# A change to a kernel

A Trainium2 kernel in raw Bass. Each change is traced through the code before it is run; then its result is given, and at the end why.

## The inputs

From the reference program:

~~~python
kernel_name = 'mk_vit_tower_d1_tok_img768_r4_b78b77'
~~~

The reference program's inputs, by name, type and shape:

~~~text
x: float32 [64, 12, 224, 224]
L0_tok_channel_weights: float32 [12, 192]
L0_attn_Wqkv_w: float32 [192, 576]
L0_attn_Wqkv_b: float32 [576]
L0_attn_sel_w: float32 [192, 2]
L0_attn_sel_b: float32 [2]
L0_attn_out_w: float32 [192, 192]
L0_attn_out_b: float32 [192]
L0_attn_temperature: float32 [1]
L0_ffn_in_weight: float32 [768, 192]
L0_ffn_in_bias: float32 [768]
L0_ffn_out_weight: float32 [768, 192]
~~~

## The kernel

This version passes the check below. Parts that the changes do not touch are left out, as marked.

~~~python
import numpy as np
import concourse.bass as bass
from concourse import mybir
from contextlib import ExitStack
B, C, IMG, PATCH, D, HEADS, HID = 64, 12, 224, 16, 192, 12, 768
N = IMG // PATCH
T = N * N
HD = D // HEADS
KSEL = int(np.ceil(np.sqrt(T)))
GB = 4
NG = B // GB
BC = GB * C
SLOTS = GB * KSEL
HALF = T // 2
# ... lines 15 to 20 left out
PF = BC + 1
# ... lines 22 to 27 left out
DH = D // 2
HP = HEADS // 2
ROWS = 2 * SLOTS
# ... lines 31 to 33 left out
HT = HID // 128
# ... lines 35 to 37 left out
OT = GB * FP
QR = 4
QB = QR * IMG
NQ = GB * C * IMG // QR // 128
TQ = 3
XT = NQ // TQ
# ... lines 44 to 51 stand in the diff
EPS = 1e-5
NEG = -10000.0
COLS = {}
_at = 0
for _name, _n in [("ident", 128), ("same", BC), ("bm2", SLOTS), ("bmzy", SLOTS), ("bmt", GB),
# ... lines 57 to 89 left out
class Steps:
    def __init__(self, sem, names):
        self.sem, self.names = sem, names.split()
    def at(self, group, name):
        return group * len(self.names) + (self.names.index(name) + 1)
def program(nc, x, cw, wqkv, bqkv, selw, selb, ow, ob, temp, w1t, b1, w2, consts, e48, e13r, out):
    f32, bf16, i32 = mybir.dt.float32, mybir.dt.bfloat16, mybir.dt.int32
    ALU, ACT, AX = mybir.AluOpType, mybir.ActivationFunctionType, mybir.AxisListType
# ... lines 98 to 102 left out
    with ExitStack() as ctx:
        def sb(name, shape, dt=f32):
            return ctx.enter_context(nc.sbuf_tensor(name, shape, dt))
        def ps(name):
            return ctx.enter_context(nc.psum_tensor(name, [128, 512], f32))
        def sem(name):
            return ctx.enter_context(nc.semaphore(name))
        K = sb("K", [128, NCOLS])
        def kc(name, rows=128):
            a, b = COLS[name]
            return K[0:rows, a:b]
# ... lines 114 to 119 left out
        W2 = sb("W2", [128, HT, D])
# ... lines 121 to 129 left out
        X = [sb(f"X{k}", [128, TQ * QB // (2 if k in ADDED else 1)]) for k in range(XT)]
        R = sb("R", [128, 2, NQ * N])
        Praw = sb("Praw", [BC, 2, NQ * 128 * N // BC])
        Pt = sb("Pt", [BC, 2, T])
        P = [sb(f"P{i}", [PF, T]) for i in range(2)]
        FM = [sb(f"FM{i}", [KM, T]) for i in range(2)]
        prod = sb("prod", [HALF, 2, BC])
        sc = {n: sb(n, [HALF, 2 * GB]) for n in ("var", "lr", "L", "t1", "t2", "s2", "den", "rden")}
        n1, n2, nC = ({n: sb(n + k, [rows, cols]) for n in ("x", "y", "h", "a", "b")}
# ... lines 139 to 146 left out
        v26, d1, d2 = (sb(n, [HALF, 4 * GB, W1]) for n in ("v26", "d1", "d2"))
        SP = sb("SP", [HALF, 4 * GB, PAIRS, W1], bf16)
# ... lines 149 to 159 left out
        idx = [sb(f"idx{i}", [SLOTS, 1], i32) for i in range(4)]
        res = sb("res", [SLOTS, D])
        h1, xh = sb("h1", [PROWS, D]), sb("xh", [PROWS, D])
        bst, mv = sb("bst", [PROWS, 6]), sb("mv", [PROWS, 2])
        XH = sb("XH", [DH + 1, 2, ROWS])
# ... lines 165 to 172 stand in the diff
        MqT = Sm[:, :, :].rearrange("p j t -> p (j t)")[0:HD, 0:HEADS * ZR].rearrange("p (h c) -> p h c", h=HEADS)
        MkT = ET[:, :, :].rearrange("p j t -> p (j t)")[0:HD, 0:HEADS * ZR].rearrange("p (h c) -> p h c", h=HEADS)
        MvT = obuf[1][:, :, :].rearrange("p j t -> p (j t)")[0:HD, 0:HEADS * ZR].rearrange("p (h c) -> p h c", h=HEADS)
        psF, psA, psC = ps("psF"), ps("psA"), ps("psC")
        psO = [ps("psO0"), ps("psO1")]
        psS = ctx.enter_context(nc.psum_tensor("psS", [128, 3, 512], f32))
        w_cw, w_sel = sem("channel_weights_loaded"), sem("selection_weights_loaded")
        w_ffn, w_att, w_out = sem("ffn_weights_loaded"), sem("attention_weights_loaded"), sem("second_layer_loaded")
        x_in = [sem(f"x_loaded{k}") for k in range(XT)]
# ... lines 182 to 201 stand in the diff
        act_G = Steps(sem("act_queries"), "rs")
        dve_G = Steps(sem("dve_queries"), "zy rm dm ix ds bs ub0 ub1")
        pe_S = Steps(sem("pe_attention"), "sc et g at")
        dve_S = Steps(sem("dve_attention"), "mx nm ri g0 g1 h1")
        act_S = Steps(sem("act_attention"), "e0 e1 e2 e3 e4 e5 n0 n1 n2 n3 n4 n5 t0 t1 t2")
        pe_C = Steps(sem("pe_chosen_ffn"), "xt fa fb f2")
        dve_C = Steps(sem("dve_chosen_ffn"), "bs ba ve xh os0 os1")
        act_C = Steps(sem("act_chosen_ffn"), "XH ga gb")
        ffn = " ".join(f"n{k}" for k in range(NF1))
        outs = " ".join(f"o{k}" for k in range(FT))
        pe_F1 = Steps(sem("pe_ffn1"), ffn)
        act_F1 = Steps(sem("act_gelu"), ffn)
        pe_F2 = Steps(sem("pe_ffn2"), outs)
# ... lines 215 to 221 stand in the diff
        def periods(engine, body, first, rounds):
            for p in range(first):
                body(0, p)
            with engine.Fori(0, rounds) as i:
# ... lines 226 to 229 left out
        def by_itself(engine):
            engine.sem_inc(passed, 1)
        def active(g):
            return not isinstance(g, int) or 0 <= g < NG
        def exists(g):
            return not isinstance(g, int) or g >= 0
        def follows(g):
            return not isinstance(g, int) or g < NG
        def landed(group, par):
            return (group - par) * 8 + 16
        def tile_in(g, k):
            return xg[bass.ds(g, 1), :, k * TQ * QB:(k + 1) * TQ * QB]
        def half_rows(g, k, h):
            return tile_in(g, k).rearrange("o p (q r w) -> (o p) q r w", q=TQ, r=2)[:, :, h, :]
# ... lines 244 to 260 stand in the diff
            f = F[u % 2]
            return (f[:, :, PR:FR].rearrange("p k (b c) -> p k b c", b=GB),
                    f[:, :, FR + BC:FC].rearrange("p k (b c) -> p k b c", b=GB))
        def kb(t):
            return t.rearrange("p (k b) -> p k b", k=2)
        def by_c(t):
            return kb(t).unsqueeze(3).broadcast_to([HALF, 2, GB, C])
        def loaded(g):
            return (g + 1) * 16
        def by_tile(t):
# ... lines 271 to 285 stand in the diff
            periods(nc.sync, body, 3, 3)
            for r in range(2):
                sp.wait_ge(sums_out[r], landed(NG - 4 + r, r))
                sp.wait_ge(y_out[r], landed(NG - 2 + r, r))
                sp.wait_ge(scat[r], landed(NG - 2 + r, r))
# ... lines 291 to 319 stand in the diff
                pool.wait_ge(y_out[e], landed(g, e))
# ... lines 321 to 357 stand in the diff
                if part == "v":
                    pool.wait_ge(pool_R2.sem, pool_R2.at(g, "y2"))
                    pool.tensor_tensor(v[:, 1, :, :, 0:C], p, by_c(sc["t1"][:, :]), ALU.mult).then_inc(pool_K.sem, 1)
                    pool.tensor_copy(v[:, 1, :, :, C], aux[:, :, :, 0]).then_inc(pool_K.sem, 1)
                    pool.wait_ge(pool_K.sem, pool_K.at(g, "by1"))
                    pool.tensor_tensor(v[:, 0, :, :, 0:C], v[:, 1, :, :, 0:C], by_c(n2["y"][:, :]), ALU.mult).then_inc(pool_K.sem, 1)
                elif part == "d1":
                    pool.wait_ge(act_K.sem, act_K.at(g, "H"))
                    pool.tensor_tensor(d1[:, :, :], v26[:, :, :], SP[:, :, 0, :], ALU.subtract).then_inc(pool_K.sem, 1)
                else:
                    pool.wait_ge(act_K.sem, act_K.at(g, "M"))
                    pool.tensor_tensor(d2[:, :, :], d1[:, :, :], SP[:, :, 3, :], ALU.subtract).then_inc(pool_K.sem, 1)
            plan = ("c:s:5 X:3:1 P:s:2 H:5:1 A:var2:2 K:v:2 K:d1:2 K:d2:2 H:0:0").split()
            def body(i, k):
# ... lines 372 to 402 stand in the diff
            def bias_first(k):
                return slice(0, DH + 1) if k == 0 else slice(0, DH)
            def weights():
                pe.wait_ge(w_cw, NW_CW * 16)
                pe.wait_ge(dve_W.sem, dve_W.at(0, "wcs"))
# ... lines 408 to 410 left out
                pe.wait_ge(dve_W.sem, dve_W.at(0, "wcr"))
# ... lines 412 to 414 left out
                pe.wait_ge(dve_W.sem, dve_W.at(0, "ws"))
# ... lines 416 to 424 left out
                for n in range(2):
                    for k in range(2):
                        mm = pe.matmul((psF, psC)[n][0:SK, 0:HID // 2], WST[bias_first(k), k, :],
                                       W1T[bias_first(k), k, n * HID // 2:(n + 1) * HID // 2], start=(k == 0), stop=(k == 1))
# ... lines 429 to 447 stand in the diff
                    mm = pe.matmul((psO[0] if h < HP else psO[1])[0:ZR, (h % HP) * ZR:(h % HP) * ZR + ZR],
                                   MqT[:, h, :], MkT[:, h, :], start=True, stop=True)
                mm.then_inc(pe_W.sem, 1)
                for h in range(HEADS):
                    j = h % HP
                    r = ZR * (h // HP)
                    mm = pe.matmul(psS[r:r + ZR, j // 2, (j % 2) * D:(j % 2) * D + D], MvT[:, h, :], Wo[:, h, :],
                                   start=True, stop=True)
                mm.then_inc(pe_W.sem, 1)
# ... lines 457 to 463 stand in the diff
                        mm = pe.matmul(psA[0:HALF, k * TMC:(k + 1) * TMC], P[r][:, k * HALF:(k + 1) * HALF], TMR[:, :],
                                       start=True, stop=True)
                elif name == "zt":
                    pe.wait_ge(dve_A.sem, dve_A.at(g, "z"))
                    by_itself(pe)
                    for k in range(2):
                        mm = pe.transpose(psA[0:ZR, k * HALF:(k + 1) * HALF], F[r][:, k, 0:ZR], kc("ident")[0:HALF, 0:HALF])
                elif name == "sl":
                    pe.wait_ge(dve_A.sem, dve_A.at(g, "sel"))
                    pe.wait_ge(act_K.sem, act_K.at(g, "k2"))
                    for k in range(2):
                        mm = pe.transpose(psA[0:GB, k * HALF:(k + 1) * HALF], TS[:, k, 1:1 + GB], kc("ident")[0:HALF, 0:HALF])
                else:
                    pe.wait_ge(dve_A.sem, dve_A.at(g, "sr"))
                    for k in range(2):
                        mm = pe.matmul(psA[0:HALF, 400 + k * GB:400 + (k + 1) * GB], srow[:, k * HALF:(k + 1) * HALF],
                                       kc("ident")[0:GB, 0:GB], start=True, stop=True)
                mm.then_inc(pe_A.sem, 1)
            def step_K(g, u, name):
# ... lines 483 to 486 left out
                to = psA[:, :].bitcast(bf16)
# ... lines 488 to 529 left out
                    pe.wait_ge(act_S.sem, act_S.at(g, "t2"))
# ... lines 531 to 544 left out
            def step_C(q, name):
# ... lines 546 to 551 left out
                elif name in ("fa", "fb"):
                    pe.wait_ge(act_C.sem, act_C.at(q, "XH" if name == "fa" else "ga"))
# ... lines 554 to 557 left out
                else:
                    pe.wait_ge(act_C.sem, act_C.at(q, "gb"))
                    for h in range(HT):
                        mm = pe.matmul(psC[0:PROWS, 0:D], actS[:, h, 0:PROWS], W2[:, h, :], start=(h == 0), stop=(h == HT - 1))
                mm.then_inc(pe_C.sem, 1)
            def step_F1(g, u, n):
                if n == 0:
# ... lines 565 to 570 stand in the diff
                          Stk1[u % 2][:, (n % 2) * (GT // 2):(n % 2 + 1) * (GT // 2)], start=True, stop=True).then_inc(pe_F1.sem, 1)
            def step_F2(g, u, i, m):
                to = psO[(i + u) % 2][0:OT, 0:D]
                if m == 0:
                    if i == 0 and isinstance(g, int) and g == 0:
                        pe.wait_ge(w_out, 16)
# ... lines 577 to 591 left out
            def body(i, k):
                for what in plan:
                    stage, step, lag = what.split(":")
# ... lines 595 to 613 left out
            pe.wait_ge(act_W.sem, act_W.at(0, "b2"))
            periods(nc.tensor, body, 6, 2)
        @block.scalar
        def _(act):
            def weights():
                act.dma_start(K[:, :], consts).then_inc(w_cw, 16)
                act.wait_ge(dve_W.sem, dve_W.at(0, "ws0"))
# ... lines 621 to 625 left out
                act.dma_start(WST[DH:DH + 1, 0, :], e13r).then_inc(w_cw, 16)
                act.dma_start(WT4[DH:DH + 1, 0, :], e48).then_inc(w_cw, 16)
# ... lines 628 to 637 stand in the diff
                act.dma_start(OB[:, :], ob.to_broadcast([ZR, D])).then_inc(w_att, 16)
            def first_group():
                act.wait_ge(pe_W.sem, pe_W.at(0, "m1"))
# ... lines 641 to 650 stand in the diff
                    for k in range(2):
# ... lines 652 to 659 stand in the diff
                                         .rearrange("p (h c) -> p h c", h=HP), ACT.Copy, scale=float(HD) ** -0.5)
                ins.then_inc(act_W.sem, 1)
# ... lines 662 to 666 left out
                ins.then_inc(act_W.sem, 1)
            def step_A(g, u, name):
                if name == "e":
                    act.wait_ge(dve_A.sem, dve_A.at(g, "D0"))
                    act.activation(Ex2[:, :, :], Dm[:, :, :], ACT.Exp).then_inc(act_A.sem, 1)
                else:
                    act.wait_ge(pe_A.sem, pe_A.at(g, "zt"))
                    if exists(g - 2):
                        act.wait_ge(pe_S.sem, pe_S.at(g - 2, "sc"))
                    act.activation(FM[u % 2][0:ZR, :], psA[0:ZR, 0:T], ACT.Copy).then_inc(act_A.sem, 1)
            def step_K(g, u, name):
                if name in "HML":
                    act.wait_ge(pool_K.sem, pool_K.at(g, {"H": "w", "M": "d1", "L": "d2"}[name]))
                    if name == "H" and exists(g - 1):
                        act.wait_ge(pe_K.sem, pe_K.at(g - 1, "tr2"))
                    src, n0, n1 = {"H": (v26, 0, 3), "M": (d1, 3, 6), "L": (d2, 6, 8)}[name]
                    act.activation(SP[:, :, n0:n1, :], src[:, :, :].unsqueeze(2).broadcast_to([HALF, 4 * GB, n1 - n0, W1]),
                                   ACT.Copy).then_inc(act_K.sem, 1)
                elif name == "k1":
# ... lines 686 to 688 left out
                    act.activation(by_tile(Stk1[u % 2]), tokens_by_tile(psA[:, :].bitcast(bf16)[0:SK, 0:GT]), ACT.Copy).then_inc(act_K.sem, 1)
                else:
                    act.wait_ge(pe_K.sem, pe_K.at(g, "tr2"))
# ... lines 692 to 701 stand in the diff
                    act.wait_ge(dve_L, XT * g + XT)
# ... lines 703 to 710 stand in the diff
                act.activation(res[:, :], psS[0:SLOTS, 0, D:2 * D], ACT.Copy).then_inc(act_G.sem, 1)
            def step_S(g, u, name):
# ... lines 713 to 727 left out
            def step_C(q, name):
# ... lines 729 to 733 left out
                else:
                    act.wait_ge(pe_C.sem, pe_C.at(q, "fa" if name == "ga" else "fb"))
                    h0, h1_ = (0, HA) if name == "ga" else (HA, HT)
                    act.activation(actS[:, h0:h1_, :].rearrange("p h (e s) -> p h e s", e=2)[:, :, :, 0:SLOTS],
                                   psC[:, 0:(h1_ - h0) * ROWS].rearrange("p (h e s) -> p h e s", e=2, s=SLOTS),
                                   ACT.Gelu).then_inc(act_C.sem, 1)
            def step_F1(g, u, n):
# ... lines 741 to 748 stand in the diff
                act.wait_ge(pe_F2.sem, pe_F2.at(g, f"o{i}"))
                if i == 0 and exists(g - 2):
                    act.wait_ge(y_out[u % 2], landed(g - 2, u % 2))
                act.activation(obuf[u % 2][:, i, :], psO[(i + u) % 2][0:OT, 0:D], ACT.Copy).then_inc(act_F2.sem, 1)
# ... lines 753 to 759 left out
            def body(i, k):
                for what in plan:
                    stage, step, lag = what.split(":")
# ... lines 763 to 778 left out
        def _(dve):
            def weights_zeroed():
# ... lines 781 to 784 left out
                dve.memset(actS[:, :, :], 0.0).then_inc(dve_W.sem, 1)
            def weights_first():
# ... lines 787 to 795 left out
                dve.tensor_scalar(UB[ZR:KM, :, :, :], kc("ident")[ZR:KM, ZR:KM].unsqueeze(1).unsqueeze(1)
                                  .broadcast_to([SLOTS, HP, 2, SLOTS]), NEG, None, ALU.mult)
                dve.memset(v26[:, :, C], 1.0)
                dve.tensor_copy(TS[:, :, 0], kc("tpos", HALF))
# ... lines 800 to 805 stand in the diff
                dve.wait_ge(dve_W.sem, dve_W.at(0, "ms2"))
                dve.tensor_scalar(WcS[:, :], WS[:, :], mean_s[:, 0:1], None, ALU.subtract).then_inc(dve_W.sem, 1)
                dve.wait_ge(dve_W.sem, dve_W.at(0, "wcs"))
                dve.tensor_scalar(WS[:, :], WcS[:, :], kc("e13", SK), None, ALU.add).then_inc(dve_W.sem, 1)
                dve.tensor_reduce(mean_r[:, :], WR[:, :], AX.X, ALU.add).then_inc(dve_W.sem, 1)
                dve.wait_ge(dve_W.sem, dve_W.at(0, "mr"))
                dve.tensor_scalar(mean_r[:, :], mean_r[:, :], 1.0 / D, None, ALU.mult).then_inc(dve_W.sem, 1)
                dve.wait_ge(dve_W.sem, dve_W.at(0, "mr2"))
                dve.tensor_scalar(WcR[:, :], WR[:, :], mean_r[:, 0:1], None, ALU.subtract).then_inc(dve_W.sem, 1)
                dve.wait_ge(dve_W.sem, dve_W.at(0, "wcr"))
                dve.tensor_copy(BW[0:ZR, :], WcR[0:ZR, :]).then_inc(dve_W.sem, 1)
                dve.tensor_copy(BW[PR:FR, :], WR[PR:FR, :]).then_inc(dve_W.sem, 1)
            def weights_moments():
                dve.wait_ge(pe_W.sem, pe_W.at(0, "ws"))
                dve.tensor_copy(WT4[0:DH, :, :], psA[0:DH, 0:2 * FR].rearrange("p (k c) -> p k c", k=2)).then_inc(dve_W.sem, 1)
                dve.tensor_copy(WST[0:DH, :, :], psC[0:DH, 0:2 * SK].rearrange("p (k c) -> p k c", k=2)).then_inc(dve_W.sem, 1)
            def weights_tokens():
                dve.wait_ge(pe_W.sem, pe_W.at(0, "c"))
                dve.memset(TMR[:, :], 0.0).then_inc(dve_W.sem, 1)
                dve.wait_ge(dve_W.sem, dve_W.at(0, "cf"))
                dve.scalar_tensor_tensor(out=TMR[0:BC, BC:2 * BC], in0=psO[0][0:BC, 0:BC], scalar=1.0 / D, in1=kc("same", BC),
                                         op0=ALU.mult, op1=ALU.mult).then_inc(dve_W.sem, 1)
                dve.wait_ge(pe_W.sem, pe_W.at(0, "sel"))
                dve.tensor_copy(sel_raw[:, :], psO[1][0:ZR, 0:2]).then_inc(dve_W.sem, 1)
                dve.wait_ge(dve_W.sem, dve_W.at(0, "raw"))
                dve.tensor_tensor(sel_d[:, :], sel_raw[:, 1:2], sel_raw[:, 0:1], ALU.subtract).then_inc(dve_W.sem, 1)
                dve.wait_ge(dve_W.sem, dve_W.at(0, "sd"))
                dve.wait_ge(w_sel, NW_SEL * 16)
                dve.reciprocal(temp_sb[:, :], temp_sb[:, :]).then_inc(dve_W.sem, 1)
                dve.wait_ge(dve_W.sem, dve_W.at(0, "sd2"))
                dve.tensor_tensor(selM2[:, 0:1], sel_d[:, :], temp_sb[:, :], ALU.mult).then_inc(dve_W.sem, 1)
                dve.wait_ge(dve_W.sem, dve_W.at(0, "s1"))
                dve.tensor_copy(TMR[0:BC, 0:BC], kc("ident")[0:BC, 0:BC]).then_inc(dve_W.sem, 1)
                aux = TMR[:, 2 * BC:TMC].rearrange("p (b c) -> p b c", c=AUX)
                dve.tensor_copy(aux[:, :, 2], kc("f0", PF)[:, 0:GB]).then_inc(dve_W.sem, 1)
                dve.tensor_scalar(aux[0:BC, :, 0], kc("bsel", BC), mean_r[0:BC, 0:1], None, ALU.mult).then_inc(dve_W.sem, 1)
                dve.tensor_scalar(aux[0:BC, :, 1], kc("bsel", BC), selM2[0:BC, 0:1], None, ALU.mult).then_inc(dve_W.sem, 1)
                dve.wait_ge(dve_W.sem, dve_W.at(0, "tz"))
                dve.tensor_scalar(aux[:, :, 2], aux[:, :, 2], selM2[0:PF, 0:1], None, ALU.mult).then_inc(dve_W.sem, 1)
# ... lines 845 to 848 left out
            def weights_parts(t):
                f, to, n = {"M": (M1f, M1S, HID), "R": (WS, RS, D)}[t]
                part, rest = M1h[:, 0:n], M1r[:, 0:n]
                dve.wait_ge(act_W.sem, act_W.at(0, "m1"))
# ... lines 853 to 855 left out
                dve.tensor_scalar(to[:, :], part, kc("mh", SK), None, ALU.mult).then_inc(dve_W.sem, 1)
# ... lines 857 to 860 left out
                dve.scalar_tensor_tensor(out=to[:, :], in0=part, scalar=kc("mm", SK), in1=to[:, :],
                                           op0=ALU.mult, op1=ALU.add).then_inc(dve_W.sem, 1)
                dve.wait_ge(dve_W.sem, dve_W.at(0, "am" + t))
                dve.tensor_copy(part, rest).then_inc(dve_W.sem, 1)
                dve.wait_ge(dve_W.sem, dve_W.at(0, "l" + t))
                dve.scalar_tensor_tensor(out=to[:, :], in0=part, scalar=kc("ml", SK), in1=to[:, :],
# ... lines 867 to 882 stand in the diff
                dve.tensor_scalar(t["h"][:, :], t["x"][:, :], -0.5, None, ALU.mult).then_inc(steps.sem, 1)
                dve.tensor_scalar(t["y"][:, :].bitcast(i32), t["x"][:, :].bitcast(i32), -0.5, float(0x5F3759DF),
                                  ALU.mult, ALU.add).then_inc(steps.sem, 1)
                for k in range(3):
                    dve.wait_ge(steps.sem, steps.at(g, f"y{k - 1}" if k else "g"))
                    dve.tensor_tensor(t["a"][:, :], t["y"][:, :], t["y"][:, :], ALU.mult).then_inc(steps.sem, 1)
                    dve.wait_ge(steps.sem, steps.at(g, f"a{k}"))
                    dve.tensor_tensor(t["b"][:, :], t["a"][:, :], t["h"][:, :], ALU.mult).then_inc(steps.sem, 1)
                    dve.wait_ge(steps.sem, steps.at(g, f"b{k}"))
                    dve.scalar_tensor_tensor(out=t["y"][:, :], in0=t["b"][:, :], scalar=1.5, in1=t["y"][:, :],
                                             op0=ALU.add, op1=ALU.mult).then_inc(steps.sem, 1)
                dve.wait_ge(steps.sem, steps.at(g, "y2"))
# ... lines 895 to 899 left out
                    dve.wait_ge(pe_A.sem, pe_A.at(g, "tm"))
# ... lines 901 to 907 left out
                        dve.wait_ge(pool_K.sem, pool_K.at(g - 1, "s2"))
                    dve.tensor_reduce(sc["var"][:, :], prod[:, :, :].rearrange("p k (b c) -> p (k b) c", c=C), AX.X, ALU.add).then_inc(dve_A.sem, 1)
                    dve.wait_ge(dve_A.sem, dve_A.at(g, "var"))
# ... lines 911 to 945 left out
                    dve.wait_ge(dve_A.sem, dve_A.at(g, "mr2"))
                    dve.tensor_scalar(mask[:, :], sl2[:, 0:T], 0.0, None, ALU.is_lt).then_inc(dve_A.sem, 1)
                    dve.wait_ge(dve_A.sem, dve_A.at(g, "mk"))
                    dve.tensor_tensor_scan(cum[:, :], kc("ones", GB), mask[:, :], 0.0, ALU.mult, ALU.add).then_inc(dve_A.sem, 1)
# ... lines 950 to 964 left out
                        dve.wait_ge(pe_S.sem, pe_S.at(g - 2, "sc"))
# ... lines 966 to 982 left out
                    dve.wait_ge(pe_S.sem, pe_S.at(g, "sc"))
# ... lines 984 to 1001 left out
                    dve.wait_ge(pe_S.sem, pe_S.at(g, "at"))
# ... lines 1003 to 1005 left out
            def stage_C(q, g, part):
                if part == "xh":
# ... lines 1008 to 1013 left out
                    dve.tensor_scalar(nC["x"][:, :], mv[:, 1:2], EPS, None, ALU.add).then_inc(dve_C.sem, 1)
                    dve.wait_ge(dve_C.sem, dve_C.at(q, "ve"))
                    rsqrt(q, dve_RC, nC)
                    dve.tensor_scalar(xh[:, :], h1[:, :], mv[:, 0:1], nC["y"][:, 0:1], ALU.subtract, ALU.mult).then_inc(dve_C.sem, 1)
                else:
                    dve.wait_ge(pe_C.sem, pe_C.at(q, "f2"))
                    for e in range(2):
                        if exists(g - 3 + e):
# ... lines 1022 to 1048 stand in the diff
                for what in plan:
                    stage, step, lag = what.split(":")
                    g, u = 4 * i + k - int(lag), (k - int(lag)) % 4
                    if not active(g):
# ... lines 1053 to 1058 left out
                    elif stage == "S":
                        if step == "g" and isinstance(g, int) and g == 0:
                            weights_bias()
                        stage_S(g, u, step, pair_of(i, k, lag))
                    elif stage == "C":
                        if u % 2:
# ... lines 1065 to 1070 stand in the diff
NW_CW = 1 + PAIRS + 2 * GB + 2
NW_SEL = 3
# ... lines 1073 to 1094 left out
~~~

## The check

Each version is built for the chip and then run in the instruction-level simulator with its race detector on. The run must end, and the outputs must be finite and agree with the reference within bounds. A version can fail by a data race, a semaphore race, a deadlock, NaN or inf, wrong values, a read of memory that it has not written, or a refusal by the build. The simulator fills memory that was never written with NaN and refuses most reads of bytes that still belong to an earlier tile. The race detector takes semaphore waits and drains, with what follows from them, as order. Queue order serves between TensorE's matmuls and transposes, except in the row-tile case below; on another engine it does not order a compute instruction's write after an earlier compute instruction's read, whatever the distance. It also counts as data races, when nothing orders them, two engines on one PSUM bank and 32-partition quadrant, reads included; two matmuls from different row tiles of one tiling mode into one bank and quadrant; and two Pool instructions in which different Q7 cores both read or both write the same 16 partitions, the cores being counted from each operand's start partition. A wait on an engine's compute instruction covers its earlier compute instructions. Most reads of SBUF or PSUM bytes last written under another tensor's name are refused, padding included.

## Change 1, to the kernel above

~~~diff
--- before.py
+++ after.py
@@ -44,8 +44,7 @@
 NT = NG * XT
 ADDED = (3,)
 HALVED = (0, 5)
-FIRST = (3, 0, 1, 2, 4, 5, 6)
-MOVED = 10
+EARLY = (0, 2, 4, 5)
 END = NG + 5
 MM = HT + 1
 NF1 = 2 * HT
@@ -165,8 +164,11 @@
         actS = sb("actS", [128, HT, 2 * ODD])
         OS = [sb(f"OS{i}", [SLOTS, D]) for i in range(2)]
         obuf = [sb(f"obuf{i}", [OT, FT, D]) for i in range(2)]
+        warm = sb("warm", [1, 1])
+        pick = actS[:, :, :].rearrange("p h s -> p (h s)")[:, 0:8 * (BC + 2)].rearrange("p (k m) -> p k m", k=8)
         spare = [t[:, :, :].rearrange("p h t -> p (h t)") for t in act_sb]
         M1f, M1r = (spare[0][0:SK, n * HID:(n + 1) * HID] for n in (0, 1))
+        X3 = spare[0][:, 2 * HID + HID // 2:2 * HID + HID // 2 + TQ * QB]
         M1h = spare[0][0:SK, 2 * HID:2 * HID + HID // 2].bitcast(bf16)
         Wqkv = spare[1][0:DH + 1, 0:6 * D].rearrange("p (k n) -> p k n", k=2)
         Wo = spare[1][0:HD, 6 * D:(6 + HEADS) * D].rearrange("p (h e) -> p h e", h=HEADS)
@@ -182,20 +184,22 @@
         x_added = {k: sem(f"x_halves_added{k}") for k in ADDED}
         x_halved = {k: sem(f"x_halved{k}") for k in HALVED}
         sums_out = [sem(f"sums_stored{k}") for k in range(2)]
-        sums_moved = [sem(f"sums_moved{k}") for k in range(2)]
         sums_back = [sem(f"sums_loaded{k}") for k in range(2)]
         y_out = [sem(f"out_stored{k}") for k in range(2)]
         scat = [sem(f"chosen_stored{k}") for k in range(2)]
         passed = sem("waits_passed")
         dve_L = sem("dve_summed_x")
+        early = {k: sem(f"first_group_halved{k}") for k in EARLY}
+        x_whole = sem("first_group_tile_loaded")
+        pe_P, dve_P = sem("sums_spread"), sem("spread_sums_added")
         pool_P = Steps(sem("pool_token_sums"), "q01 q23 p")
         pe_A = Steps(sem("pe_tokens"), "tm zt sl st")
         dve_A = Steps(sem("dve_tokens"), "cp pr var ve z lr L D1 D0 den rden sel m8a mr1 m8b fx mr2 mk cs sr S S2")
         act_A = Steps(sem("act_tokens"), "fm e")
         newton = "h g " + " ".join(f"{n}{k}" for k in range(3) for n in "aby")
         dve_R1, dve_RC = (Steps(sem(f"dve_rsqrt_{k}"), newton) for k in ("ln1", "lnC"))
-        pool_R2 = Steps(sem("pool_rsqrt_ln2"), "h g " + " ".join(f"{n}{k}" for k in range(3) for n in "abcy"))
-        pool_K = Steps(sem("pool_stacks"), "t1 t2 s2 v2 by1 mean w d1 d2")
+        pool_R2 = Steps(sem("rsqrt_ln2"), "h g " + " ".join(f"{n}{k}" for k in range(3) for n in "abcy"))
+        pool_K = Steps(sem("stacks_made"), "t1 t2 s2 v2 by1 mean w d1 d2")
         act_K = Steps(sem("act_stacks"), "H M L k1 k2")
         pe_K = Steps(sem("pe_stacks"), "tr1 tr2")
         pe_G = Steps(sem("pe_queries"), "ga u rs")
@@ -215,7 +219,7 @@
         act_F2 = Steps(sem("act_out"), outs)
         pe_W = Steps(sem("pe_weights"), "wt ws c sel m1 q k v a4 b2")
         splits = "h r1 ah m r2 am l al"
-        dve_W = Steps(sem("dve_weights"), "wr0 ws0 xh0 h10 as0 ini idb ms ms2 wcs rf mr mr2 wcr bw0 bw1 wt ws cf cf2 raw sd sd2 s1 tp tz tmm tmd tmb "
+        dve_W = Steps(sem("dve_weights"), "wr0 ws0 xh0 h10 as0 ini idb pk ms ms2 wcs rf mr mr2 wcr bw0 bw1 wt ws cf cf2 raw sd sd2 s1 tp tz tmm tmd tmb "
                       + " ".join(f"{n}{t}" for t in "MR" for n in splits.split()) + " ob")
         act_W = Steps(sem("act_weights"), "m1 q k v a4 b2")
         block = ctx.enter_context(nc.Block())
@@ -244,17 +248,15 @@
         def half_tile(k):
             return X[k][:, :].rearrange("p (q w) -> p q w", q=TQ)
         def pieces():
-            for a in range(3):
-                at = 0
-                while at < NQ * 128 * N // BC:
-                    k, off = divmod(a * (NQ * 128 * N // BC) + at, NQ * N)
-                    n = min(NQ * N - off, NQ * 128 * N // BC - at)
-                    yield a, k, off, at, n
-                    at += n
-        def tiles_of(g):
-            return FIRST if isinstance(g, int) and g < 2 else range(XT)
-        def summed(g, t):
-            return XT * g + list(tiles_of(g)).index(t) + 1
+            half = HALF * 4
+            for bank in range(2):
+                for a in range(3):
+                    at = 0
+                    while at < half:
+                        k, off = divmod((2 * a + bank) * half + at, NQ * N)
+                        n = min(NQ * N - off, half - at)
+                        yield bank, a, k, off, at, n, (a, at) == (0, 0), (a, at + n) == (2, half)
+                        at += n
         def pair_of(i, k, lag):
             return 2 * i + (k - int(lag)) // 2
         def features(u):
@@ -271,15 +273,48 @@
             return t[:, :].rearrange("p (i m) -> p i m", i=FT)
         def tokens_by_tile(ap):
             return ap.rearrange("p (m i) -> p i m", i=FT)
+        def rsqrt_ln2(engine, g, steps, t):
+            by_itself(engine)
+            engine.tensor_scalar(t["h"][:, :], t["x"][:, :], -0.5, None, ALU.mult).then_inc(steps.sem, 1)
+            engine.tensor_scalar(t["y"][:, :].bitcast(i32), t["x"][:, :].bitcast(i32), -0.5, float(0x5F3759DF),
+                               ALU.mult, ALU.add).then_inc(steps.sem, 1)
+            for k in range(3):
+                engine.wait_ge(steps.sem, steps.at(g, f"y{k - 1}" if k else "g"))
+                engine.tensor_tensor(t["a"][:, :], t["y"][:, :], t["y"][:, :], ALU.mult).then_inc(steps.sem, 1)
+                engine.wait_ge(steps.sem, steps.at(g, f"a{k}"))
+                engine.tensor_tensor(t["b"][:, :], t["a"][:, :], t["h"][:, :], ALU.mult).then_inc(steps.sem, 1)
+                engine.wait_ge(steps.sem, steps.at(g, f"b{k}"))
+                by_itself(engine)
+                engine.tensor_scalar(t["b"][:, :], t["b"][:, :], 1.5, None, ALU.add).then_inc(steps.sem, 1)
+                engine.wait_ge(steps.sem, steps.at(g, f"c{k}"))
+                engine.tensor_tensor(t["y"][:, :], t["b"][:, :], t["y"][:, :], ALU.mult).then_inc(steps.sem, 1)
+            engine.wait_ge(steps.sem, steps.at(g, "y2"))
+        def second_variance(engine, g):
+            engine.wait_ge(dve_R1.sem, dve_R1.at(g, "y2"))
+            if exists(g - 1):
+                engine.wait_ge(pool_K.sem, pool_K.at(g - 1, "w"))
+            by_itself(engine)
+            engine.tensor_scalar(sc["t1"][:, :], n1["y"][:, :], 1.0, None, ALU.add).then_inc(pool_K.sem, 1)
+            engine.wait_ge(pool_K.sem, pool_K.at(g, "t1"))
+            engine.tensor_tensor(sc["t2"][:, :], sc["t1"][:, :], sc["t1"][:, :], ALU.mult).then_inc(pool_K.sem, 1)
+            engine.wait_ge(pool_K.sem, pool_K.at(g, "t2"))
+            engine.tensor_tensor(sc["s2"][:, :], sc["t2"][:, :], sc["var"][:, :], ALU.mult).then_inc(pool_K.sem, 1)
+            engine.wait_ge(pool_K.sem, pool_K.at(g, "s2"))
+            by_itself(engine)
+            engine.tensor_scalar(n2["x"][:, :], sc["s2"][:, :], EPS, None, ALU.add).then_inc(pool_K.sem, 1)
+            engine.wait_ge(pool_K.sem, pool_K.at(g, "v2"))
+            rsqrt_ln2(engine, g, pool_R2, n2)
         @block.sync
         def _(sp):
             def body(i, k):
                 g = 4 * i + k - 1
-                for t in tiles_of(g + 1):
+                for t in (3, 0, 1, 2, 4, 5, 6) if isinstance(g, int) and g == 0 else range(XT):
                     if active(g + 1):
-                        if exists(g):
-                            sp.wait_ge(dve_L, summed(g, t))
-                        if t in ADDED:
+                        if exists(g) and not (isinstance(g, int) and g == 0 and t in ADDED):
+                            sp.wait_ge(dve_L, XT * g + t + 1)
+                        if t in ADDED and not exists(g):
+                            sp.dma_start(X3, tile_in(g + 1, t).rearrange("o p q -> (o p) q")).then_inc(x_whole, 16)
+                        elif t in ADDED:
                             sp.dma_start(half_tile(t), half_rows(g + 1, t, 0)).then_inc(x_in[t], 16)
                         else:
                             sp.dma_start(X[t][:, :], tile_in(g + 1, t).rearrange("o p q -> (o p) q")).then_inc(x_in[t], 16)
@@ -291,29 +326,23 @@
         @block.gpsimd
         def _(pool):
             def add_halves(g, t):
-                pool.wait_ge(x_in[t], loaded(g))
+                pool.wait_ge(x_in[t], loaded(g - 1))
                 by_itself(pool)
                 pool.dma_start(half_tile(t), half_rows(g, t, 1), accum_op=ALU.add).then_inc(x_added[t], 16)
-            def halve(g, t):
+            def halve(g, t, done):
                 pool.wait_ge(x_in[t], loaded(g))
                 v = X[t][:, :].rearrange("p (q r w) -> p q r w", q=TQ, r=QR)
-                pool.tensor_tensor(v[:, :, 0:2, :], v[:, :, 0:2, :], v[:, :, 2:4, :], ALU.add).then_inc(x_halved[t], 1)
+                pool.tensor_tensor(v[:, :, 0:2, :], v[:, :, 0:2, :], v[:, :, 2:4, :], ALU.add).then_inc(done[t], 1)
             def sum_quarters(g, r):
-                if isinstance(g, int) and g < 2:
-                    pool.wait_ge(sums_moved[r], MOVED * 16)
-                else:
-                    pool.wait_ge(sums_back[r], landed(g - 2, r))
-                if exists(g - 1):
-                    pool.wait_ge(pool_P.sem, pool_P.at(g - 1, "p"))
+                pool.wait_ge(sums_back[r], landed(g - 2, r))
+                if exists(g - 3):
+                    pool.wait_ge(pool_P.sem, pool_P.at(g - 3, "p"))
                 raw = Praw[:, r, :].rearrange("p (i q j) -> p q i j", i=N, q=4)
                 t = Pt[:, :, :].rearrange("p k (i j) -> p k i j", i=N)
                 pool.tensor_tensor(t[:, 0], raw[:, 0], raw[:, 1], ALU.add).then_inc(pool_P.sem, 1)
                 pool.tensor_tensor(t[:, 1], raw[:, 2], raw[:, 3], ALU.add).then_inc(pool_P.sem, 1)
-                pool.wait_ge(pool_P.sem, pool_P.at(g, "q23"))
-                if exists(g - 2):
-                    pool.wait_ge(pe_A.sem, pe_A.at(g - 2, "tm"))
-                else:
-                    pool.wait_ge(dve_W.sem, dve_W.at(0, "ini"))
+                pool.wait_ge(pool_P.sem, pool_P.at(g - 2, "q23"))
+                pool.wait_ge(pe_A.sem, pe_A.at(g - 2, "tm"))
                 pool.tensor_tensor(P[r][0:BC, :], Pt[:, 0, :], Pt[:, 1, :], ALU.add).then_inc(pool_P.sem, 1)
             def store_chosen(g, k, e, q):
                 pool.wait_ge(dve_C.sem, dve_C.at(q, f"os{e}"))
@@ -321,37 +350,6 @@
                 by_itself(pool)
                 pool.indirect_dma_start(orows, bass.IndirectOffsetOnAxis(ap=idx[k][:, 0:1], axis=0), OS[e][:, :], None
                                         ).then_inc(scat[e], 16)
-            def rsqrt(g, steps, t):
-                by_itself(pool)
-                pool.tensor_scalar(t["h"][:, :], t["x"][:, :], -0.5, None, ALU.mult).then_inc(steps.sem, 1)
-                pool.tensor_scalar(t["y"][:, :].bitcast(i32), t["x"][:, :].bitcast(i32), -0.5, float(0x5F3759DF),
-                                   ALU.mult, ALU.add).then_inc(steps.sem, 1)
-                for k in range(3):
-                    pool.wait_ge(steps.sem, steps.at(g, f"y{k - 1}" if k else "g"))
-                    pool.tensor_tensor(t["a"][:, :], t["y"][:, :], t["y"][:, :], ALU.mult).then_inc(steps.sem, 1)
-                    pool.wait_ge(steps.sem, steps.at(g, f"a{k}"))
-                    pool.tensor_tensor(t["b"][:, :], t["a"][:, :], t["h"][:, :], ALU.mult).then_inc(steps.sem, 1)
-                    pool.wait_ge(steps.sem, steps.at(g, f"b{k}"))
-                    by_itself(pool)
-                    pool.tensor_scalar(t["b"][:, :], t["b"][:, :], 1.5, None, ALU.add).then_inc(steps.sem, 1)
-                    pool.wait_ge(steps.sem, steps.at(g, f"c{k}"))
-                    pool.tensor_tensor(t["y"][:, :], t["b"][:, :], t["y"][:, :], ALU.mult).then_inc(steps.sem, 1)
-                pool.wait_ge(steps.sem, steps.at(g, "y2"))
-            def second_variance(g):
-                pool.wait_ge(dve_R1.sem, dve_R1.at(g, "y2"))
-                if exists(g - 1):
-                    pool.wait_ge(pool_K.sem, pool_K.at(g - 1, "w"))
-                by_itself(pool)
-                pool.tensor_scalar(sc["t1"][:, :], n1["y"][:, :], 1.0, None, ALU.add).then_inc(pool_K.sem, 1)
-                pool.wait_ge(pool_K.sem, pool_K.at(g, "t1"))
-                pool.tensor_tensor(sc["t2"][:, :], sc["t1"][:, :], sc["t1"][:, :], ALU.mult).then_inc(pool_K.sem, 1)
-                pool.wait_ge(pool_K.sem, pool_K.at(g, "t2"))
-                pool.tensor_tensor(sc["s2"][:, :], sc["t2"][:, :], sc["var"][:, :], ALU.mult).then_inc(pool_K.sem, 1)
-                pool.wait_ge(pool_K.sem, pool_K.at(g, "s2"))
-                by_itself(pool)
-                pool.tensor_scalar(n2["x"][:, :], sc["s2"][:, :], EPS, None, ALU.add).then_inc(pool_K.sem, 1)
-                pool.wait_ge(pool_K.sem, pool_K.at(g, "v2"))
-                rsqrt(g, pool_R2, n2)
             def stage_K(g, u, part):
                 p, aux = features(u)
                 v = v26[:, :, :].rearrange("p (k b s) c -> p s k b c", k=2, b=GB)
@@ -372,31 +370,28 @@
                 for what in plan:
                     stage, step, lag = what.split(":")
                     g, u = 4 * i + k - int(lag), (k - int(lag)) % 4
-                    if not active(g) or (isinstance(g, int) and (g == 0 or g == 1 and stage in "XH")):
+                    if not active(g) or (isinstance(g, int) and (g == 0 or g == 1 and stage in "PXH")):
                         continue
                     if stage == "X":
                         add_halves(g, int(step))
                     elif stage == "H":
-                        halve(g, int(step))
+                        halve(g, int(step), x_halved)
                     elif stage == "P":
                         sum_quarters(g, u % 2)
                     elif stage == "K":
                         stage_K(g, u, step)
                     elif stage == "A":
-                        second_variance(g)
+                        second_variance(pool, g)
                     elif u % 2:
                         for e in range(2):
                             store_chosen(g - 1 + e, u - 1 + e, e, pair_of(i, k, lag))
-            add_halves(0, 3)
-            halve(0, 0)
-            halve(0, 5)
+            for t in EARLY:
+                halve(0, t, early)
             add_halves(1, 3)
-            sum_quarters(0, 0)
-            halve(1, 0)
-            second_variance(0)
+            halve(1, 0, x_halved)
             for part in ("v", "d1", "d2"):
                 stage_K(0, 0, part)
-            halve(1, 5)
+            halve(1, 5, x_halved)
             periods(nc.gpsimd, body, 5, 2)
         @block.tensor
         def _(pe):
@@ -429,19 +424,25 @@
                 mm.then_inc(pe_W.sem, 1)
                 pe.wait_ge(w_att, NW_ATT * 16)
                 pe.wait_ge(act_W.sem, act_W.at(0, "m1"))
-                banks = [(psS[:, 0], psS[:, 1]), (psS[:, 2], psO[1][:, :]), (psC[:, :], psF[:, :])]
+                banks = [(psS[:, 0], psS[:, 1]), (psS[:, 2], psA[:, :]), (psC[:, :], psF[:, :])]
                 for m in range(3):
-                    if m == 1:
-                        pe.wait_ge(dve_W.sem, dve_W.at(0, "raw"))
-                    if m == 2:
-                        pe.wait_ge(dve_W.sem, dve_W.at(0, "tmb"))
-                        step_A(0, 0, "tm")
                     for h in range(HEADS):
                         to = banks[m][h // HP][0:HD, (h % HP) * ZR:(h % HP) * ZR + ZR]
                         for k in range(2):
                             mm = pe.matmul(to, Wqkv[bias_first(k), k, m * D + h * HD:m * D + h * HD + HD],
                                            WT4[bias_first(k), k, 0:ZR], start=(k == 0), stop=(k == 1))
                     mm.then_inc(pe_W.sem, 1)
+                    if m == 1:
+                        spread_sums(0)
+                        pe.wait_ge(act_W.sem, act_W.at(0, "k"))
+                        step_A(0, 0, "tm")
+            def spread_sums(g):
+                pe.wait_ge(dve_L, XT * g + XT)
+                pe.wait_ge(dve_W.sem, dve_W.at(0, "tmb"))
+                for bank, a, k, off, at, n, first, last in pieces():
+                    mm = pe.matmul(psO[bank][0:BC, at:at + n], pick[:, k, 2 - a:2 - a + BC], R[:, g, off:off + n],
+                                   start=first, stop=last)
+                mm.then_inc(pe_P, 1)
             def weights_attention():
                 pe.wait_ge(act_W.sem, act_W.at(0, "v"))
                 for h in range(HEADS):
@@ -457,7 +458,10 @@
             def step_A(g, u, name):
                 r = u % 2
                 if name == "tm":
-                    pe.wait_ge(pool_P.sem, pool_P.at(g, "p"))
+                    if isinstance(g, int) and g < 2:
+                        pe.wait_ge(dve_P, 2 * g + 2)
+                    else:
+                        pe.wait_ge(pool_P.sem, pool_P.at(g - 2, "p"))
                     if exists(g - 1):
                         pe.wait_ge(dve_A.sem, dve_A.at(g - 1, "S2"))
                     for k in range(2):
@@ -565,6 +569,8 @@
                     pe.wait_ge(act_K.sem, act_K.at(g, "k1"))
                     if isinstance(g, int) and g == 0:
                         pe.wait_ge(dve_W.sem, dve_W.at(0, "alM"))
+                if n == 10 and isinstance(g, int) and g == 0:
+                    spread_sums(1)
                 if exists(g if n else g - 1):
                     pe.wait_ge(act_F1.sem, act_F1.at(g if n else g - 1, f"n{(n - 1) % NF1}"))
                 pe.matmul(psF[:, 0:GT // 2], M1S[:, (n // 2) * 128:(n // 2 + 1) * 128],
@@ -628,10 +634,8 @@
                 act.dma_start(Wsel[0:DH, :, :], selw.rearrange("(k d) n -> d k n", k=2)).then_inc(w_sel, 16)
                 act.dma_start(Wsel[DH:DH + 1, 0, :], selb).then_inc(w_sel, 16)
                 act.dma_start(temp_sb[:, :], temp.to_broadcast([ZR, 1])).then_inc(w_sel, 16)
-                act.wait_ge(x_in[1], loaded(0))
                 act.dma_start(W1T[0:DH, :, :], w1t.rearrange("(k d) n -> d k n", k=2)).then_inc(w_ffn, 16)
                 act.dma_start(W1T[DH:DH + 1, 0, :], b1).then_inc(w_ffn, 16)
-                act.wait_ge(x_in[4], loaded(0))
                 act.dma_start(Wqkv[0:DH, :, :], wqkv.rearrange("(k d) n -> d k n", k=2)).then_inc(w_att, 16)
                 act.dma_start(Wqkv[DH:DH + 1, 0, :], bqkv).then_inc(w_att, 16)
                 act.dma_start(Wo[:, :, :], ow.rearrange("(h d) e -> d h e", h=HEADS)).then_inc(w_att, 16)
@@ -641,10 +645,7 @@
                 for k in range(2):
                     ins = act.activation(M1f[:, k * HID // 2:(k + 1) * HID // 2], (psF, psC)[k][0:SK, 0:HID // 2], ACT.Copy)
                 ins.then_inc(act_W.sem, 1)
-                act.wait_ge(x_in[6], loaded(0))
-                act.dma_start(W2[:, :, :], w2.rearrange("(h p) e -> p h e", h=HT)).then_inc(w_out, 16)
-                move_sums(0)
-                banks = [(psS[:, 0], psS[:, 1]), (psS[:, 2], psO[1][:, :]), (psC[:, :], psF[:, :])]
+                banks = [(psS[:, 0], psS[:, 1]), (psS[:, 2], psA[:, :]), (psC[:, :], psF[:, :])]
                 for m in range(3):
                     name, to = [("q", MqT), ("k", MkT), ("v", MvT)][m]
                     act.wait_ge(pe_W.sem, pe_W.at(0, name))
@@ -652,8 +653,12 @@
                         ins = act.activation(to[:, k * HP:(k + 1) * HP, :],
                                              banks[m][k][0:HD, 0:HP * ZR].rearrange("p (h c) -> p h c", h=HP), ACT.Copy)
                     ins.then_inc(act_W.sem, 1)
+                    if m == 1:
+                        act.wait_ge(x_in[6], loaded(0))
+                        act.dma_start(W2[:, :, :], w2.rearrange("(h p) e -> p h e", h=HT)).then_inc(w_out, 16)
                 step_A(0, 0, "fm")
                 step_A(0, 0, "e")
+                act.activation(warm[:, :], kc("ones", 1)[:, 0:1], ACT.Gelu)
                 act.wait_ge(pe_W.sem, pe_W.at(0, "a4"))
                 for k in range(2):
                     ins = act.activation(A4[:, k * HP:(k + 1) * HP, :], psO[k][0:ZR, 0:HP * ZR]
@@ -692,10 +697,6 @@
                     if exists(g - 2):
                         act.wait_ge(pe_F2.sem, pe_F2.at(g - 2, f"o{FT - 1}"))
                     act.activation(by_tile(Stk2[u % 2]), tokens_by_tile(psA[:, :].bitcast(bf16)[0:SK, 0:GT]), ACT.Copy).then_inc(act_K.sem, 1)
-            def move_sums(g):
-                act.wait_ge(dve_L, XT * g + XT)
-                for a, k, off, at, n in pieces():
-                    act.dma_start(Praw[a:BC:3, g, at:at + n], R[k:128:8, g, off:off + n]).then_inc(sums_moved[g], 16)
             def step_R(g, u, name):
                 r = u % 2
                 if name == "st":
@@ -703,8 +704,8 @@
                     act.dma_start(scratch[bass.ds(g, 1)].rearrange("o p q -> (o p) q"), R[:, r, :]).then_inc(sums_out[r], 16)
                 else:
                     act.wait_ge(sums_out[r], landed(g - 2, r))
-                    if exists(g - 2):
-                        act.wait_ge(pool_P.sem, pool_P.at(g - 2, "q23"))
+                    if exists(g - 4):
+                        act.wait_ge(pool_P.sem, pool_P.at(g - 4, "q23"))
                     act.dma_start(Praw[:, r, :], sums_in[bass.ds(g, 1)].rearrange("o p q -> (o p) q")).then_inc(sums_back[r], 16)
             def step_G(g, u, name):
                 act.wait_ge(pe_G.sem, pe_G.at(g, "rs"))
@@ -741,8 +742,6 @@
                 act.wait_ge(pe_F1.sem, pe_F1.at(g, f"n{n}"))
                 if n == 0 and isinstance(g, int) and g == 0:
                     act.wait_ge(dve_W.sem, dve_W.at(0, "alR"))
-                if n == 10 and isinstance(g, int) and g == 0:
-                    move_sums(1)
                 act.activation(act_sb[u % 2][:, n // 2, (n % 2) * (GT // 2):(n % 2 + 1) * (GT // 2)],
                                psF[:, 0:GT // 2], ACT.Gelu).then_inc(act_F1.sem, 1)
             def step_F2(g, u, i):
@@ -800,6 +799,9 @@
                 dve.tensor_copy(base[:, :], kc("row0", SLOTS))
                 dve.memset(m8b[:, :], -7.0).then_inc(dve_W.sem, 1)
                 dve.tensor_copy(identb[:, :], kc("ident")).then_inc(dve_W.sem, 1)
+                dve.wait_ge(dve_W.sem, dve_W.at(0, "as0"))
+                dve.tensor_copy(pick[:, :, 2:2 + BC].rearrange("p k (b a) -> p k b a", a=3)[:, :, :, 0],
+                                kc("ident").rearrange("p (b k) -> p k b", k=8)).then_inc(dve_W.sem, 1)
                 dve.tensor_reduce(mean_s[:, :], WS[:, :], AX.X, ALU.add).then_inc(dve_W.sem, 1)
                 dve.wait_ge(dve_W.sem, dve_W.at(0, "ms"))
                 dve.tensor_scalar(mean_s[:, :], mean_s[:, :], 1.0 / D, None, ALU.mult).then_inc(dve_W.sem, 1)
@@ -867,16 +869,23 @@
                                            op0=ALU.mult, op1=ALU.add).then_inc(dve_W.sem, 1)
                 dve.wait_ge(dve_W.sem, dve_W.at(0, "al" + t))
             def sum_tile(g, r, t):
-                if t in HALVED:
-                    dve.wait_ge(x_halved[t], g + 1)
-                else:
-                    dve.wait_ge((x_added if t in ADDED else x_in)[t], loaded(g))
+                first = isinstance(g, int) and g == 0
+                half = t in (EARLY if first else HALVED)
+                if half and first:
+                    dve.wait_ge(early[t], 1)
+                elif half:
+                    dve.wait_ge(x_halved[t], g)
+                elif t in ADDED:
+                    dve.wait_ge(x_whole if first else x_added[t], 16 if first else loaded(g - 1))
+                else:
+                    dve.wait_ge(x_in[t], loaded(g))
                 if t == 0 and isinstance(g, int) and g in (2, 3):
-                    dve.wait_ge(sums_moved[r], MOVED * 16)
+                    dve.wait_ge(pe_P, g - 1)
                 elif t == 0 and exists(g - 4):
                     dve.wait_ge(sums_out[r], landed(g - 4, r))
-                v = X[t][:, :].rearrange("p (q r j l) -> p q j r l", q=TQ, r=2 if t in ADDED else QR, j=N)
-                v = v[:, :, :, 0:2, :] if t in HALVED else v
+                v = X3 if t in ADDED and first else X[t][:, :]
+                v = v.rearrange("p (q r j l) -> p q j r l", q=TQ, r=2 if t in ADDED and not first else QR, j=N)
+                v = v[:, :, :, 0:2, :] if half else v
                 dve.tensor_reduce(R[:, r, t * TQ * N:(t + 1) * TQ * N].rearrange("p (q j) -> p q j", q=TQ),
                                   v, AX.XY, ALU.add).then_inc(dve_L, 1)
             def rsqrt(g, steps, t):
@@ -1022,27 +1031,36 @@
                             dve.wait_ge(scat[e], landed(g - 3 + e, e))
                         r = ODD * e
                         dve.tensor_tensor(OS[e][:, :], psC[r:r + SLOTS, 0:D], h1[r:r + SLOTS, :], ALU.add).then_inc(dve_C.sem, 1)
+            def add_spread(g):
+                dve.wait_ge(pe_P, g + 1)
+                for h in range(2):
+                    dve.tensor_reduce(P[g][0:BC, h * HALF:(h + 1) * HALF].rearrange("p (i j) -> p i j", j=N),
+                                      psO[h][0:BC, 0:4 * HALF].rearrange("p (i d j) -> p i j d", d=4, j=N), AX.X, ALU.add
+                                      ).then_inc(dve_P, 1)
             def first_group():
-                for t in FIRST[0:3]:
+                sum_tile(0, 0, 0)
+                sum_tile(0, 0, 1)
+                weights_first()
+                sum_tile(0, 0, 2)
+                weights_moments()
+                sum_tile(0, 0, 3)
+                weights_tokens()
+                for t in range(4, XT):
                     sum_tile(0, 0, t)
-                weights_first()
-                sum_tile(0, 0, FIRST[3])
-                weights_moments()
-                for t in FIRST[4:]:
-                    sum_tile(0, 0, t)
-                weights_tokens()
                 weights_parts("M")
+                add_spread(0)
                 stage_A(0, 0, "var")
+                second_variance(dve, 0)
                 stage_A(0, 0, "log")
                 weights_parts("R")
-                sum_tile(1, 1, FIRST[0])
+                sum_tile(1, 1, 0)
                 stage_A(0, 0, "sel")
-                for t in FIRST[1:5]:
+                for t in range(1, 5):
                     sum_tile(1, 1, t)
                 stage_A(0, 0, "top")
-                sum_tile(1, 1, FIRST[5])
+                sum_tile(1, 1, 5)
                 stage_A(0, 0, "slots")
-                sum_tile(1, 1, FIRST[6])
+                sum_tile(1, 1, 6)
             plan = ("A:sel:2 S:g:3 L:0:0 A:top:2 S:at:3 A:slots:2 G:ga:2 C:xh:3 L:1:0 G:u:2 L:2:0 S:sc:2 A:var:1 "
                     "A:log:1 S:ri:2 L:3:0 L:4:0 C:os:3 L:5:0 L:6:0").split()
             def body(i, k):
@@ -1065,6 +1083,8 @@
                             stage_C(pair_of(i, k, lag), g, step)
                     else:
                         {"A": stage_A, "G": stage_G}[stage](g, u, step)
+                        if step == "u" and isinstance(g, int) and g == 0:
+                            add_spread(1)
             weights_zeroed()
             first_group()
             periods(nc.vector, body, 8, 2)
~~~

### Trace

1. Hunks in order.
- Constants: FIRST and MOVED go, EARLY=(0,2,4,5) comes.
- SBUF: `warm` [1,1]; `pick` is a view of actS; `X3` is a view of act_sb[0].
- Semaphores: sums_moved goes; early (4), x_whole, pe_P and dve_P come. The pool_R2 and pool_K strings are renamed and dve_W gains `pk`.
- `pieces()` yields matmul pieces per bank. rsqrt_ln2 and second_variance take an engine.
- Sync: group 0's tile 3 loads whole into X3, and the load order changes.
- Pool: early halvings; pool_P counts from group 2.
- PE: q/k/v banks use psA instead of psO[1]; spread_sums writes psO; tm waits on dve_P for groups 0 and 1.
- Act: move_sums goes, some waits go, W2's load moves, and a warm Gelu comes.
- DVE: pk copy, sum_tile waits, add_spread, new order of first_group, add_spread(1) after G:u of group 0.

2. Sizes: BC=48, N=14, T=196, HALF=98, NQ=21, XT=7, TQ*QB=2688. Each R row has 294 words, and 8*294=2352=3*784. Does `pieces()` cover everything? half=392.
- Bank 0, a=0: k0 off0 n294; k1 off0 n98 at 294. a=1 (position 784): k2 off196 n98; k3 off0 n294. a=2 (position 1568): k5 off98 n196; k6 off0 n196.
- Bank 1, a=0 (392): k1 off98 n196; k2 off0 n196. a=1 (1176): k4 n294; k5 n98. a=2 (1960): k6 off196 n98; k7 n294.
All 8*294 words appear once, and every piece stays under column 392 of 512. Covered.

3. Selection: `pick[:, k, 2+3b]` = ident[p, 8b+k], and the lhsT is `pick[:, k, 2-a:2-a+BC]`. Output row m reads column m+2-a, nonzero at m=3b+a, p=8b+k. The old move was `Praw[a:BC:3] <- R[k:128:8]`, the same mapping. The largest column is 50=BC+2. The copy's shapes are [128,8,16] on both sides.

4. PSUM bits: only (a,at)==(0,0) has start. By the Trainium skill's PSUM page, that clears the bank over the quadrants written (0 and 1) and sets only the columns written. The a=0 tail (294..391 in bank 0, 196..391 in bank 1) has clear bits, so it overwrites; a=1 and a=2 add. Unselected rows add 0*R, and R is fully written because of `dve_L, XT*g+XT`. Correct sums.

5. pick's bytes: actS is zeroed (as0), `dve.wait_ge(... "as0")` precedes the pk copy, and PE waits for tmb, later than pk. Increment order ini, idb, pk, ms matches the name list. Does pick spoil actS padding later? f2 reads `actS[:, h, 0:PROWS]`; Gelu rewrites only 0:SLOTS per half, so padding columns may hold 1.0. They reach only psC rows that the OS add, `psC[r:r+SLOTS]`, does not take. Finite and unused.
Is the first Gelu into actS after spread_sums(1)? It waits for pe_C "fa" of pair 0, which holds group 1; the printed DVE plan places C at lag 3. That PE step would have to follow F1(0,10), whose place is in the left-out PE plan.

6. add_spread: psO[h][0:48,0:392] as (i7 d4 j14), reduced over d, into P[h*98...] as (i7 j14). The old `(i q j)` sum gives the same values. P's initial rows are ordered: pe_P follows tmb, which follows ini. One PSUM input, fp32 SBUF output: legal.

7. psO for group 0. Earlier DVE reads (cf, cf2, raw) precede tmb, which spread_sums waits for. DVE reads after pe_P>=1. The a4 matmuls overwrite psO only after tm's `dve_P, 2*g+2`=2. Closed on both sides.

8. psA for k. Was psA still being read? DVE reads WT4 from it (`wt`) before `ws`. PE has read WST for m1, and WST is written at ws; act's m1 wait follows that. tm overwrites psA after `act_W.at(0,"k")`. Act's k copy depends only on pe_W k, incremented before spread_sums. No cycle and no bank conflict.

9. X3: columns 1920..4608 of spare[0]. With GT=GB*T=784, the tile has 6*784=4704 columns. M1f is 0..768, M1r 768..1536, M1h 1536..1920, so there is no overlap. The first F1 gelu into act_sb[0] waits for alR, later on DVE than the X3 reduction. sum_tile waits x_whole 16 and uses r=QR=4, four summed quarters. Closed.

10. Tile counts. x_in[3] skips group 0: group 1 gives 16, and add_halves(1) waits loaded(0)=16. sum(1,3) waits x_added 16; group 2 waits 32. Sync loads X[3] for group 1 with no wait, and nothing used X[3] before. Group 2's load waits dve_L 7+4=11, after sum(1,3). Other tiles wait XT*g+t+1; sums run in t order in both first groups.
early[t] is 1 once. x_halved starts at group 1: halve(1) makes 1, sum(1) waits 1, group 15 waits 15. The pool's skip list covers groups 0 and 1 for X and H.

11. pool_P. Group 2 is the first, at index 0. `exists(g-3)` is false at 2, and at group 3 the wait is at(0,"p"). The P[0] write at group 2 waits pe_A tm(0), which covers DVE's write of P[0] as well. tm(2) waits at(0,"p"). Act's Praw reload for group 4 waits at(0,"q23"), the reading of group 2; groups 2 and 3 find Praw unused. R reuse: sum(2,·,0) waits pe_P 1 and sum(3) waits 2. Exact.

12. second_variance on DVE for group 0: t1,t2,s2,v2 make pool_K 4; pool then adds by1 (5), mean and w after waiting pool_R2 y2. All DVE increments precede that wait, and pool's own group 1 increments come later still, so the two incrementers are ordered. Every dependent pair inside has a wait. It waits dve_R1 y2; does stage_A "var" contain the rsqrt? That part is left out; names `var ve z` suggest it.
The waits' value chain: pool_K.at(0,"by1")=5 is right.

13. Pool's start: EARLY halvings, add_halves(1,3), halve(1,0) after dve_L 1, stage_K after DVE. DVE reaches second_variance by: sums 0-6, tokens, M parts (act m1), add_spread(0), tm. PE's spread needs only dve_L 7 and tmb. None needs a later pool step. halve(1,5) stays after stage_K as before. No cycle.

14. Group 1's spread: at F1(0,10) PE waits dve_L 14; the old code had act wait for 14 there, holding PE at n11. sum(1,6) follows slots(0) on DVE, in first_group. add_spread(1) on DVE at k=2 sits after G:u and before S:sc. One cycle would need PE, before F1(0,10), to wait for a later DVE step, another DVE, before sum(1,6), to wait for a PE step after F1(0,10); the PE plan is left out. F2(0) needs all F1(0) results, so it comes after spread_sums(1); whether tm(1), which waits dve_P 4, stands before F2(0,0) is again in the left-out plan. The printed lines show no fault.

15. warm: K's ones row is loaded, since act has waited for PE, which waited for w_cw. warm is never read. The removed x_in[1] and x_in[4] waits guarded bytes in none of the weight targets printed. W2's load is still waited through w_out.

16. Weighing: no fault is established. The riskiest new access is psO shared by spread_sums, DVE's reduction and later matmuls; tm's dve_P wait closes it for group 0. For group 1 the closing depends on PE's plan. The forecast is that the version passes, with a deadlock or a psO race as the remaining risk.

Verdict before the run: it passes the check (chance of passing: 78 in 100).

### Result

The version passed the check. It also gave the right result on a Trainium2 chip.

## Why change 1 passed

A near version failed with a semaphore race:

~~~text
SemaphoreRace: DVE (I-5858) waits for semaphore $108 x_loaded3 >= 16, which can be met by SP (I-55) (incremented it to 16) and also by SP (I-59) (incremented it to 32): on hardware the wait may pass after either.
~~~

From that version to this one (the hunks that bear on the fault; 2 others are left out):

~~~diff
--- before.py
+++ after.py
@@ -191,4 +191,5 @@
         dve_L = sem("dve_summed_x")
         early = {k: sem(f"first_group_halved{k}") for k in EARLY}
+        x_whole = sem("first_group_tile_loaded")
         pe_P, dve_P = sem("sums_spread"), sem("spread_sums_added")
         pool_P = Steps(sem("pool_token_sums"), "q01 q23 p")
@@ -312,5 +314,5 @@
                             sp.wait_ge(dve_L, XT * g + t + 1)
                         if t in ADDED and not exists(g):
-                            sp.dma_start(X3, tile_in(g + 1, t).rearrange("o p q -> (o p) q")).then_inc(x_in[t], 16)
+                            sp.dma_start(X3, tile_in(g + 1, t).rearrange("o p q -> (o p) q")).then_inc(x_whole, 16)
                         elif t in ADDED:
                             sp.dma_start(half_tile(t), half_rows(g + 1, t, 0)).then_inc(x_in[t], 16)
@@ -325,5 +327,5 @@
         def _(pool):
             def add_halves(g, t):
-                pool.wait_ge(x_in[t], loaded(g))
+                pool.wait_ge(x_in[t], loaded(g - 1))
                 by_itself(pool)
                 pool.dma_start(half_tile(t), half_rows(g, t, 1), accum_op=ALU.add).then_inc(x_added[t], 16)
@@ -874,6 +876,6 @@
                 elif half:
                     dve.wait_ge(x_halved[t], g)
-                elif t in ADDED and not first:
-                    dve.wait_ge(x_added[t], loaded(g - 1))
+                elif t in ADDED:
+                    dve.wait_ge(x_whole if first else x_added[t], 16 if first else loaded(g - 1))
                 else:
                     dve.wait_ge(x_in[t], loaded(g))
~~~

The delicate place is the two first loads of tile 3. Group 0's goes to `X3`. Group 1's goes to `half_tile(3)`, and sync skips its `dve_L` wait because of `not (isinstance(g, int) and g == 0 and t in ADDED)`. Nothing therefore makes the second load wait for the reader of the first.

In the near version both added 16 to `x_in[3]`. The message shows the result: DVE's wait for `x_loaded3 >= 16` can be met by I-55 (to 16) or I-59 (to 32). The Trainium skill's DMA page states the chip side: with two DMAs in flight on one semaphore, early completions of the second can fill the count before the first has landed.

The passing version gives `X3` its own `x_whole`, and `sum_tile` waits that for 16. `x_in[3]` then starts with group 1, and `add_halves` waits `loaded(g - 1)`, 16. Group 2's load is held by `dve_L` at 7+3+1=11. That is the sum of tile 3 in group 1, which follows `x_added[3]` at 16 and so the pool's wait. No wait on `x_in[3]` is left with a second load in flight.

The trace in hindsight. Steps 9 and 10 decided it: `x_whole` at 16, `x_in[3]` starting at group 1, and group 2 held at 11. They checked counts and never asked whether two loads could meet one wait. Step 16 ranked psO as riskiest instead.

Step 3, "The largest column is 50": the slice ends at 50 exclusive, so the largest index is 49. Step 7, "Earlier DVE reads (cf, cf2, raw)": `cf` counts the memset of `TMR`; the psO reads are cf2 and raw.

Steps 5 and 14 rested on the left-out PE plan, and step 12 on the left-out body of stage_A "var". The simulator pass, with a right result on the chip, shows no failure from the deadlock and psO doubts there.

To carry over. When a change lets a second DMA be issued with nothing ordering it after the first one's completion or after the wait of the first one's reader, for example by giving it another buffer and dropping a wait, check that the two do not increment the same semaphore, unless every wait on it counts both, and recount every wait on it.
